# A change to a kernel

A Trainium2 kernel in Tile. Each change is traced through the code before it is run; then its result is given, and at the end why.

## The kernel

This version passes the check below.

~~~python
import math
from contextlib import ExitStack
import concourse.bass as bass
import concourse.tile as tile
from concourse import mybir
from concourse._compat import with_exitstack
from concourse.masks import make_identity
F32 = mybir.dt.float32
F32R = mybir.dt.float32r
AF = mybir.ActivationFunctionType
ALU = mybir.AluOpType
AX = mybir.AxisListType
P = 128
HD = 16
HP = 32
KS = 4 * HD
HG = 4
EPS_LN = 1e-5
EPS = 1e-6
Q_B = 128.0
ROPE_BASE = 10000.0
TWO_PI_HI = 6.28125
TWO_PI_LO = 2.0 * math.pi - 6.28125
ROUND = 1.5 * 2.0**23
SIN_MAX = 3.1415925
@with_exitstack
def xattn_ffn(
    ctx: ExitStack,
    tc: tile.TileContext,
    x: bass.AP,
    ctxT: bass.AP,
    pos: bass.AP,
    wq: bass.AP,
    wkv: bass.AP,
    wout: bass.AP,
    bout: bass.AP,
    wfcT: bass.AP,
    wprojT: bass.AP,
    out: bass.AP,
):
    nc = tc.nc
    B, S, D = x.shape
    C = ctxT.shape[1]
    F = wfcT.shape[1]
    NT = S // P
    NTT = B * NT
    KD, KC, KF = D // P, C // P, F // P
    NH = D // HD
    NG = NH // HG
    NS = 4
    NU = NT * HG // 2
    LEAD = 12
    FIRST = 10
    NES = 4
    VS = HD + 1
    FB = F // 512
    WARM = 24
    XH = 3
    RATE, RATE_END = 1.3, 1.1
    UB = 5
    PSUM = bass.MemoryType.PSUM
    const = ctx.enter_context(tc.tile_pool(name="const", bufs=1))
    big = ctx.enter_context(tc.tile_pool(name="big", bufs=1))
    small = ctx.enter_context(tc.tile_pool(name="small", bufs=4))
    dram = ctx.enter_context(tc.tile_pool(name="dram", bufs=1, space=bass.MemoryType.DRAM))
    x_sb = big.tile([P, NTT, D], F32, name="x_sb")
    wq_sb = big.tile([P, KD, D], F32, name="wq_sb", tag="w0")
    wkv_sb = big.tile([P, KC, 2 * D], F32, name="wkv_sb", tag="w1")
    wout_sb = big.tile([P, KD, D], F32, name="wout_sb")
    bout_sb = const.tile([P, D], F32, name="bout_sb")
    wfc_d = dram.tile([D, F], F32, name="wfc_d")
    wproj_d = dram.tile([F, D], F32, name="wproj_d")
    q_st, k_st = {}, {}
    q_d = [dram.tile([4 * D, S], F32, name=f"q_d{b}") for b in range(B)]
    k_d = [dram.tile([4 * D, S], F32, name=f"k_d{b}") for b in range(B)]
    av_d = [dram.tile([NG * P, S], F32, name=f"av_d{b}") for b in range(B)]
    rden_d = [dram.tile([NH, S], F32, name=f"rden_d{b}") for b in range(B)]
    trig_d = dram.tile([2, B, 2, HD // 2, S], F32, name="trig_d")
    attn = ExitStack()
    apool = attn.enter_context(tc.tile_pool(name="apool", bufs=2))
    ps_s = attn.enter_context(tc.tile_pool(name="ps_s", bufs=3, space=PSUM))
    ps_v = attn.enter_context(tc.tile_pool(name="ps_v", bufs=1, space=PSUM))
    ps_t = attn.enter_context(tc.tile_pool(name="ps_t", bufs=1, space=PSUM))
    ordered = {
        mybir.EngineType.PE,
        mybir.EngineType.DVE,
        mybir.EngineType.Activation,
        mybir.EngineType.SP,
        mybir.EngineType.Pool,
    }
    order = tc.manual_schedule(engines=ordered)
    order.__enter__()
    def load_x(b, t0=0, n=NT):
        nc.sync.dma_start(
            x_sb[:, b * NT + t0 : b * NT + t0 + n, :],
            x[b, t0 * P : (t0 + n) * P, :].rearrange("(t p) d -> p t d", p=P),
        )
    ctx_tiles = {}
    def load_ctx(b):
        ctx_tiles[b] = apool.tile([P, KC, S], F32, name=f"c_sb{b}", tag="c_sb", bufs=1)
        nc.sync.dma_start(ctx_tiles[b], ctxT[b].rearrange("(k p) s -> p k s", p=P))
    def load_columns(dst, w, c0, c1):
        nc.sync.dma_start(dst[:, :, c0:c1], w[:, c0:c1].rearrange("(k p) n -> p k n", p=P))
    NC = HD // 2
    W0 = S // NC
    first_sb = apool.tile([P, D], F32, name="first_sb", tag="low", bufs=1)
    pick = first_sb[:, 0 : 2 * P].rearrange("p (n m) -> p n m", n=2)
    by_chunk, by_row = first_sb[:, 2 * P : 2 * P + NC], first_sb[:, 2 * P + NC : 2 * P + 3 * NC]
    trig_sb = apool.tile([P, 4, B, W0], F32, name="trig_sb", tag="es", bufs=NES)
    def load_pos(queue, b):
        queue.dma_start(
            trig_sb[:, 0, b, :],
            pos[b]
            .rearrange("a (c w) -> (a c) w", c=NC)
            .unsqueeze(0)
            .to_broadcast([P // 2 // NC, 2 * NC, W0]),
        )
    for b in range(B):
        load_pos(nc.scalar, b)
    for t in range(NT):
        load_x(0, t, 1)
    load_ctx(0)
    load_columns(wkv_sb, wkv, 0, P)
    load_columns(wq_sb, wq, 0, P)
    load_columns(wkv_sb, wkv, P, D)
    load_columns(wq_sb, wq, P, D)
    load_columns(wkv_sb, wkv, D, 2 * D)
    load_x(1)
    ones = const.tile([P, P], F32, name="ones")
    nc.gpsimd.memset(ones, 1.0)
    ident = const.tile([P, P], F32, name="ident")
    make_identity(nc, ident)
    mhalf = const.tile([P, NT], F32, name="mhalf")
    nc.gpsimd.memset(mhalf, -0.5)
    row = apool.tile([P, P], F32, name="row", tag="avs", bufs=1)
    r4 = row.rearrange("p (n i c) -> p n i c", n=2, i=4)
    for i in range(4):
        nc.gpsimd.memset(r4[:, :, i, :], ROPE_BASE ** (-i / 4.0))
    col = const.tile([P, 2], F32, name="col")
    nc.gpsimd.memset(col[0 : P // 2, 1:2], math.pi / 2)
    nc.gpsimd.memset(col[P // 2 : P, 1:2], 0.0)
    nc.vector.tensor_tensor(row, row, ident, ALU.mult)
    nc.vector.tensor_reduce(col[:, 0:1], row, AX.X, ALU.add)
    nc.vector.tensor_reduce(by_chunk, ident.rearrange("p (x c) -> p c x", c=NC), AX.X, ALU.add)
    nc.vector.tensor_reduce(by_row, ident.rearrange("p (x c) -> p x c", c=NC), AX.X, ALU.add)
    for n, e, sign in ((0, 0, 1.0), (0, 1, 1.0), (1, 0, -1.0), (1, 1, 1.0)):
        nc.vector.tensor_scalar(
            pick[:, n, :].rearrange("p (h e f) -> p e h f", e=2, f=NC)[:, e],
            by_row[:, n * NC : (n + 1) * NC].unsqueeze(1).to_broadcast([P, P // HD, NC]),
            sign,
            None,
            ALU.mult,
        )
    mparts = []
    for i in range(2):
        mp = apool.tile([P, NT, P], F32, name=f"mparts{i}", tag=f"mparts{i}", bufs=1)
        nc.gpsimd.memset(mp, 0.0)
        mparts.append(mp)
    sel_col = const.tile([P, 2], F32, name="sel_col")
    sel = const.tile([P, 2, P], F32R, name="sel")
    def make_sel():
        nc.vector.tensor_reduce(
            sel_col,
            ident.rearrange("p (h c) -> p h c", h=2)[:, :, 0:4].rearrange(
                "p h (l r) -> p r h l", r=2
            ),
            AX.XY,
            ALU.add,
        )
        for r in range(2):
            nc.vector.tensor_scalar(sel[:, r, :], ones, sel_col[:, r : r + 1], None, ALU.mult)
    VW = NH * VS + HD
    va = []
    for i in range(2):
        va_i = big.tile([P, NT, VW], F32, name=f"va{i}", tag=f"va{i}")
        nc.gpsimd.memset(va_i, 1.0)
        va.append(va_i)
    def rstd(var, scale, eps, n, name):
        r = small.tile([P, n], F32, name=name, tag=f"rstd{n}")
        if prologue[0]:
            nc.vector.tensor_scalar(r, var, eps, None, ALU.add)
            nc.gpsimd.tensor_tensor(r, r, mhalf[:, :n], ALU.pow)
            return r
        nc.gpsimd.tensor_scalar(r, var, scale, eps, ALU.mult, ALU.add)
        nc.gpsimd.tensor_tensor(r, r, mhalf[:, :n], ALU.pow)
        return r
    trig = big.tile([P, 2, 2, S], F32, name="trig", tag="w5")
    def angles(ang, at, turns):
        e = nc.vector
        e.tensor_scalar(ang, at, col[:, 0:1], col[:, 1:2], ALU.mult, ALU.add)
        e.tensor_scalar(turns, ang, 0.5 / math.pi, ROUND, ALU.mult, ALU.add)
        e.tensor_scalar(turns, turns, ROUND, None, ALU.subtract)
        for part in (TWO_PI_HI, TWO_PI_LO):
            e.scalar_tensor_tensor(ang, turns, -part, ang, ALU.mult, ALU.add)
        e.tensor_scalar(ang, ang, SIN_MAX, -SIN_MAX, ALU.min, ALU.max)
    def first_trig():
        at, ang, turns, sines = (trig_sb[:, n, 0, :] for n in range(4))
        angles(ang, at, turns)
        nc.scalar.activation(sines, ang, AF.Sin)
        wide = apool.tile([P, S], F32, name="wide", tag="sl")
        nc.vector.tensor_tensor(
            wide.rearrange("p (c w) -> p c w", c=NC),
            sines.unsqueeze(1).to_broadcast([P, NC, W0]),
            by_chunk.unsqueeze(2).to_broadcast([P, NC, W0]),
            ALU.mult,
        )
        tp = ps_s.tile([P, 2, S], F32, name="trig_p", tag="s")
        for n in range(2):
            product(tp[:, n, :], pick[:, n, :], wide, True, True)
        for n in range(2):
            nc.scalar.copy(trig[:, 0, n, :], tp[:, n, :])
    def trig_tables():
        at, ang, turns, sines = (trig_sb[:, n, 1:B, :] for n in range(4))
        half = P // 2
        angles(ang, at, turns)
        def store():
            nc.scalar.activation(sines, ang, AF.Sin)
            nc.scalar.activation(turns[half:, :], ang[half:, :], AF.Sin, scale=-1.0)
            for n, j, src in ((0, 0, sines), (0, 1, sines), (1, 0, turns), (1, 1, sines)):
                nc.sync.dma_start(
                    trig_d[n, 1:B, j].rearrange("b r (c w) -> (r c) b w", w=W0),
                    src[n * half : (n + 1) * half, :],
                )
        return store
    def load_trig(b):
        for n in range(2):
            nc.sync.dma_start(
                trig[:, b % 2, n, :],
                trig_d[n, b]
                .rearrange("j r t -> (j r) t")
                .unsqueeze(0)
                .to_broadcast([P // HD, HD, S]),
            )
    later = {}, {}
    def put_off(k, f, end=0):
        later[end].setdefault(k, []).append(f)
    def run(k, end=0):
        for f in later[end].pop(k, []):
            f()
    def bank(name, spare=False):
        if spare:
            return ps_v.tile([P, S], F32, name=name, tag="v")
        if prologue[0]:
            return ps_s.tile([P, 2, S], F32, name=name, tag="s")[:, 0, :]
        return ps_t.tile([P, S], F32, name=name, tag="t")
    prologue = [True]
    norms = {}
    def norm1(b, t):
        if t == 0:
            norms[b] = [small.tile([P, NT, 2], F32, name=f"mv1_{b}", tag="mv1")]
        mv = norms[b][0]
        st = small.tile([P, 6], F32, name=f"st1_{b}_{t}", tag="st1")
        nc.vector.bn_stats(st, x_sb[:, b * NT + t, :])
        nc.vector.bn_aggr(mv[:, t, :], st)
        if t == NT - 1:
            norms[b].append(rstd(mv[:, :, 1], 1.0, EPS_LN, NT, f"r1_{b}"))
    xh, xT = {}, {}
    def normed(b, t):
        tt = b * NT + t
        mv, r = norms[b]
        tag, bufs = ("oth", 2) if (b, t) == (0, XH) else ("xh", XH)
        xh[b, t] = apool.tile([P, D], F32, name=f"xh{tt}", tag=tag, bufs=bufs)
        nc.vector.tensor_scalar(
            xh[b, t], x_sb[:, tt, :], mv[:, t, 0:1], r[:, t : t + 1], ALU.subtract, ALU.mult
        )
    def add_bias(b, t):
        nc.gpsimd.tensor_tensor(
            x_sb[:, b * NT + t, :], x_sb[:, b * NT + t, :], bout_sb, ALU.add
        )
    def product(p, w, x, start, stop):
        for j in range(P // HP):
            nc.tensor.matmul(
                p[j * HP : (j + 1) * HP, :],
                w[:, j * HP : (j + 1) * HP],
                x,
                start=start,
                stop=stop,
            )
    class Chore:
        def __init__(self, name, steps, step, post, cost=1.0, ready=0):
            self.name, self.steps, self.step, self.post = name, steps, step, post
            self.cost, self.ready, self.done = cost, ready, 0
            self.spare = False
        def go(self):
            if self.done == 0:
                self.p = bank(self.name, self.spare)
            self.step(self.p, self.done)
            self.done += 1
            return self.done == self.steps
    def tokens(b, t, ready=0):
        def step(tp, _):
            if t == 0:
                xT[b] = big.tile([P, KD, S], F32, name=f"xT{b}", tag="w4")
            for k in range(KD):
                nc.tensor.transpose(
                    tp[:, k * P : (k + 1) * P], xh[b, t][:, k * P : (k + 1) * P], ident
                )
        def post(tp, k):
            put_off(
                k + 1,
                lambda: nc.scalar.copy(
                    xT[b][:, :, t * P : (t + 1) * P], tp.rearrange("p (k n) -> p k n", k=KD)
                ),
            )
            if b > 0 and t + XH < NT:
                put_off(k + 1, lambda: normed(b, t + XH), 1)
        return Chore(f"xtp{b}_{t}", 1, step, post, 0.7, ready)
    stored = set()
    SWAP = [(p // HD) * HD + (p + HD // 2) % HD for p in range(32)]
    def heads(b, n, what):
        name = f"{what}{b}_{n}"
        steps = KD if what == "q" else KC
        def step(p, k):
            src, w = (xT[b], wq_sb) if what == "q" else (ctx_tiles[b], wkv_sb)
            product(p, w[:, k, n * P : (n + 1) * P], src[:, k, :], k == 0, k == steps - 1)
        def post(p, k):
            e = nc.gpsimd
            rot = apool.tile([P, S], F32, name=f"rot_{name}", tag="rot")
            oth = apool.tile([P, S], F32, name=f"oth_{name}", tag="oth")
            tags, bufs = (("xh", "xh"), XH) if name == "k0_1" else (("sh", "sl"), 2)
            high = apool.tile([P, S], F32R, name=f"sh_{name}", tag=tags[0], bufs=bufs)
            low = apool.tile([P, S], F32, name=f"sl_{name}", tag=tags[1], bufs=bufs)
            dst = (q_d if what == "q" else k_d)[b][n * 4 * P : (n + 1) * 4 * P, :]
            rows = dst.rearrange("(p k) s -> k p s", k=4)
            def swap():
                nc.vector.stream_shuffle(oth, rot, SWAP)
                e.tensor_tensor(oth, oth, trig[:, b % 2, 1, :], ALU.mult)
                e.tensor_tensor(rot, rot, trig[:, b % 2, 0, :], ALU.mult)
                e.tensor_tensor(rot, rot, oth, ALU.add)
                e.tensor_copy(high, rot)
                e.tensor_tensor(low, rot, high.bitcast(F32), ALU.subtract)
            def store(part, blocks):
                for i in blocks:
                    nc.sync.dma_start(rows[i], part)
                if part is not high_f:
                    stored.add((b, n, what))
            high_f = high.bitcast(F32)
            hs, ls = PARTS[what]
            put_off(k + 1, lambda: nc.scalar.copy(rot, p))
            put_off(k + 1, swap, 1)
            put_off(k + 4, lambda: store(high_f, hs), 1)
            put_off(k + 5, lambda: store(low, ls), 1)
        return Chore(f"{what}p{name}", steps, step, post)
    PARTS = {"q": ((0, 2), (1, 3)), "k": ((0, 1), (2, 3))}
    def first_heads(what, p):
        keys = what == "k"
        rot = apool.tile([P, S], F32, name=f"rot_{what}", tag="rot")
        oth = apool.tile([P, S], F32, name=f"oth_{what}", tag="oth")
        high = apool.tile([P, S], F32R, name=f"sh_{what}", tag="sh")
        low = apool.tile([P, S], F32, name=f"sl_{what}", tag="sl")
        e = nc.vector
        nc.scalar.copy(rot, p)
        e.tensor_tensor(low, p, trig[:, 0, 0, :], ALU.mult)
        e.stream_shuffle(oth, rot, SWAP)
        e.tensor_tensor(oth, oth, trig[:, 0, 1, :], ALU.mult)
        e.tensor_tensor(rot, low, oth, ALU.add)
        if keys:
            nc.scalar.copy(high, rot)
        else:
            e.tensor_copy(high, rot)
        (nc.gpsimd if keys else e).tensor_tensor(low, rot, high.bitcast(F32), ALU.subtract)
        return high.bitcast(F32), low
    def first_stacks(what, high, low):
        keys = what == "k"
        st = big.tile([P, 2, S], F32R, name=f"{what}_st0", tag=f"{what}_st0")
        (k_st if keys else q_st)[0] = st
        for r in range(2):
            for queue, part, ks in ((nc.sync, high, 0), (nc.scalar, low, 1)):
                for k in PARTS[what][ks]:
                    queue.dma_start(
                        st.bitcast(F32)[k:P:4, r, :], part[r * HP : (r + 1) * HP, :]
                    )
    def second_stacks():
        for what in "kq":
            rows = (q_d if what == "q" else k_d)[0][4 * 2 * HP : 4 * 4 * HP, :].rearrange(
                "(p k) s -> k p s", k=4
            )
            for part, ks in zip(parts[what], PARTS[what]):
                for k in ks:
                    nc.sync.dma_start(rows[k], part[2 * HP : 4 * HP, :])
        load_stacks(1)
    def values(b, t):
        def step(p, k):
            product(
                p,
                ctx_tiles[b][:, k, t * P : (t + 1) * P],
                wkv_sb[:, k, D : 2 * D],
                k == 0,
                k == KC - 1,
            )
        def post(p, k):
            put_off(
                k + 1,
                lambda: nc.scalar.copy(
                    va[b % 2][:, t, 0 : NH * VS].rearrange("p (h d) -> p h d", d=VS)[:, :, 0:HD],
                    p.rearrange("p (h d) -> p h d", d=HD),
                ),
            )
        return Chore(f"vp{b}_{t}", KC, step, post)
    def load_stacks(i):
        b, g = divmod(i, NG)
        r0 = g * HG * KS
        for n, st, d in (("k", k_st, k_d), ("q", q_st, q_d)):
            st[i] = big.tile([P, 2, S], F32R, name=f"{n}_st{i}", tag=f"{n}_st{i % NS}")
            nc.sync.dma_start(
                st[i].bitcast(F32),
                d[b][r0 : r0 + HG * KS, :].rearrange("(r p) s -> p r s", p=P),
            )
    half_rows = [slice(h * KS, (h + 1) * KS) for h in range(2)]
    mx = {}
    mrows = {}
    def logits(i, u):
        t, r = divmod(u, 2)
        lp = ps_s.tile([P, 2, S], F32, name=f"lp{i}_{u}", tag="s")
        for h, rows in enumerate(half_rows):
            nc.tensor.matmul(
                lp[:, h, :],
                q_st[i][rows, r, t * P : (t + 1) * P],
                k_st[i][rows, r, :],
                start=True,
                stop=True,
            )
        return lp
    def maxima(i, u, lp):
        t, r = divmod(u, 2)
        if u == 0:
            mx[i] = small.tile([P, NT, 2, 2], F32, name=f"mx{i}", tag="mx")
        nc.vector.tensor_reduce(mx[i][:, t, :, r], lp, AX.X, ALU.max, negate=True)
        if u == NU - 1:
            mp = mparts[i % 2].rearrange("p t (h c) -> p t h c", h=2)
            high = mp[:, :, :, 0:2]
            nc.vector.tensor_copy(high.bitcast(F32R), mx[i])
            nc.vector.tensor_tensor(
                mp[:, :, :, 2:4].bitcast(F32R), mx[i], high, ALU.subtract
            )
    def place_maxima(i):
        def step(tp, _):
            for t in range(NT):
                nc.tensor.transpose(tp[:, t * P : (t + 1) * P], mparts[i % 2][:, t, :], ident)
        def post(tp, k):
            mrows[i] = apool.tile([P, S], F32R, name=f"mrows{i}", tag="mrows")
            put_off(k + 1, lambda: nc.scalar.copy(mrows[i], tp))
        return Chore(f"mtp{i}", 1, step, post, 0.7)
    def exponentials(i, u):
        c, r = divmod(u, 2)
        sp = ps_s.tile([P, 2, S], F32, name=f"sp{i}_{u}", tag="s")
        for h, rows in enumerate(half_rows):
            nc.tensor.matmul(
                sp[:, h, :],
                k_st[i][rows, r, c * P : (c + 1) * P],
                q_st[i][rows, r, :],
                start=True,
                stop=False,
            )
        for h, rows in enumerate(half_rows):
            nc.tensor.matmul(
                sp[:, h, :], sel[rows, r, :], mrows[i][rows, :], start=False, stop=True
            )
        es = apool.tile([P, 2, S], F32, name=f"es{i}_{u}", tag="es", bufs=NES)
        nc.scalar.activation(es, sp, AF.Exp, scale=1.0 / math.sqrt(HD))
        return es
    def weigh(i, c, es, av):
        b, g = divmod(i, NG)
        for r in range(2):
            for h in range(2):
                j = 2 * r + h
                v0 = (g * HG + j) * VS
                nc.tensor.matmul(
                    av[j * HP : (j + 1) * HP, :],
                    va[b % 2][:, c, v0 : v0 + HP],
                    es[r][:, h, :],
                    start=c == 0,
                    stop=c == NT - 1,
                )
    aT = {}
    def attended(i, av, k):
        b, g = divmod(i, NG)
        n = g // 2
        avs = apool.tile([P, S], F32, name=f"avs{i}", tag="avs", bufs=1)
        nc.scalar.copy(avs, av)
        nc.sync.dma_start(av_d[b][g * P : (g + 1) * P, :], avs)
        if g == 0:
            aT[b] = big.tile([P, KD, S], F32, name=f"aT{b}", tag="aT", bufs=2)
        if g % 2 == 0:
            return
        rows = av_d[b][n * 2 * P : (n + 1) * 2 * P, :].rearrange("(h r) s -> h r s", r=HP)
        W = 2 * HG * S // P
        den = small.tile([P, W], F32, name=f"den{i}", tag="den", bufs=2)
        rec = rden_d[b][n * 2 * HG : (n + 1) * 2 * HG, :]
        def fetch():
            nc.sync.dma_start(den, rows[:, HD, :].rearrange("h (q w) -> h q w", w=W))
            nc.sync.dma_start(aT[b][:, n, :], rows[:, 0:HD, :])
        def invert():
            nc.vector.reciprocal(den, den)
            nc.sync.dma_start(rec.rearrange("h (q w) -> (h q) w", w=W), den)
        def spread():
            rb = big.tile([P, S], F32, name=f"rb{i}", tag="rb")
            nc.sync.dma_start(rb, rec.unsqueeze(1).to_broadcast([2 * HG, HD, S]))
            nc.gpsimd.tensor_tensor(aT[b][:, n, :], aT[b][:, n, :], rb, ALU.mult)
        put_off(k + 2, fetch, 1)
        put_off(k + 6, invert, 1)
        put_off(k + 7, spread, 1)
    def projected(b, t, ready=0):
        def step(p, k):
            product(
                p,
                aT[b][:, k, t * P : (t + 1) * P],
                wout_sb[:, k, :],
                k == 0,
                k == KD - 1,
            )
        tt = b * NT + t
        def post(p, k):
            put_off(
                k + 1, lambda: nc.vector.tensor_tensor(x_sb[:, tt, :], p, x_sb[:, tt, :], ALU.add)
            )
        return Chore(f"op{b}_{t}", KD, step, post, 1.0, ready)
    NW = F // P
    wsums = const.tile([P, 2 * NW], F32, name="wsums")
    gam_fc = const.tile([P, 3], F32, name="gam_fc")
    gam_pr = const.tile([P, 3], F32, name="gam_pr")
    def chunk(c):
        if c < NW:
            k, n = divmod(c, FB)
            rows, cols = slice(k * P, (k + 1) * P), slice(n * 512, (n + 1) * 512)
            return wfcT[rows, cols], wfc_d[rows, cols], gam_fc
        rows = slice((c - NW) * P, (c - NW + 1) * P)
        return wprojT[rows, :], wproj_d[rows, :], gam_pr
    def sum_chunk(c, k):
        w = apool.tile([P, D], F32, name=f"wm{c}", tag="wch", bufs=4)
        nc.sync.dma_start(w, chunk(c)[0])
        put_off(
            k + 4,
            lambda: nc.vector.tensor_reduce(
                wsums[:, c : c + 1], w, AX.X, ALU.add, apply_absolute_value=True
            ),
            1,
        )
    def sign_chunk(c, k):
        w = apool.tile([P, D], F32, name=f"ws{c}", tag="wch", bufs=4)
        src, dst, gam = chunk(c)
        nc.sync.dma_start(w, src)
        low = apool.tile([P, D], F32, name=f"low{c}", tag="low", bufs=1)
        def signs():
            nc.vector.scalar_tensor_tensor(w, w, gam[:, 1:2], low, ALU.is_gt, ALU.subtract)
        put_off(k + 2, lambda: nc.gpsimd.tensor_scalar(low, w, gam[:, 2:3], None, ALU.is_lt), 1)
        put_off(k + 5, signs, 1)
        put_off(k + 6, lambda: nc.sync.dma_start(dst, w), 1)
    def mean_abs(layer, gam):
        total = small.tile([P, 1], F32, name=f"total{layer}", tag="total")
        nc.vector.tensor_reduce(
            total, wsums[:, layer * NW : (layer + 1) * NW], AX.X, ALU.add
        )
        def step(gp, _):
            nc.tensor.matmul(gp[:, 0:1], ones, total, start=True, stop=True)
        def post(gp, k):
            def f():
                nc.vector.tensor_scalar(gam[:, 0:1], gp[:, 0:1], 1.0 / (F * D), None, ALU.mult)
                nc.vector.tensor_scalar(gam[:, 1:2], gam[:, 0:1], EPS, 0.5, ALU.add, ALU.mult)
                nc.vector.tensor_scalar(gam[:, 2:3], gam[:, 1:2], -1.0, None, ALU.mult)
            put_off(k + 1, f)
        return Chore(f"gp{layer}", 1, step, post, 0.3)
    wproj_sb = {}
    def load_second(i):
        for n in "kq":
            f = len(wproj_sb)
            w = big.tile([P, 2, D], F32R, name=f"wproj{f}", tag=f"{n}_st{i % NS}")
            nc.sync.dma_start(
                w.bitcast(F32),
                wproj_d[f * P : (f + 2) * P, :].rearrange("(k p) n -> p k n", p=P),
            )
            for k in range(2):
                wproj_sb[f + k] = w[:, k, :]
    mv1, f1, dT = {}, {}, {}
    def stats(i):
        st = small.tile([P, 6], F32, name=f"st2_{i}", tag="st2")
        mv1[i] = small.tile([P, 2], F32, name=f"mv2_{i}", tag="mv2")
        nc.vector.bn_stats(st, x_sb[:, i, :])
        nc.vector.bn_aggr(mv1[i], st)
        f1[i] = rstd(mv1[i][:, 1:2], 1.0 + EPS, EPS * EPS_LN, 1, f"r_a{i}")
    def prepare(i, pool, tag, bufs=2):
        d = pool.tile([P, D], F32, name=f"d{i}", tag=tag, bufs=bufs)
        nc.vector.tensor_scalar(
            d, x_sb[:, i, :], mv1[i][:, 0:1], f1[i], ALU.subtract, ALU.mult
        )
        return d
    def first_T(i, d, tp):
        b, t = divmod(i, NT)
        if t == 0:
            dT[b] = (
                big.tile([P, KD, S], F32R, name=f"dTh{b}", tag="aT", bufs=2),
                big.tile([P, KD, S], F32R, name=f"dTl{b}", tag=f"va{b % 2}"),
            )
        for k in range(KD):
            nc.tensor.transpose(tp[:, k, :], d[:, k * P : (k + 1) * P], ident)
        def split():
            high, low = (x[:, :, t * P : (t + 1) * P] for x in dT[b])
            nc.scalar.copy(high, tp)
            nc.vector.tensor_tensor(low, tp, high.bitcast(F32), ALU.subtract)
        return split
    def first_chore(t, ready):
        split = []
        def step(p, _):
            split.append(first_T(t, first_d.pop(t), p.rearrange("p (k n) -> p k n", k=KD)))
        return Chore(f"tp_d{t}", 1, step, lambda p, k: put_off(k + 1, split[0]), 0.7, ready)
    n_groups = B * NG
    n_units = n_groups * NU
    k0 = 0
    p = bank("warm")
    for n in range(WARM):
        product(p[:, 0:P], ones, ones, True, True)
    first_trig()
    for t in range(NT):
        norm1(0, t)
    for t in range(NT):
        normed(0, t)
    store_tables = trig_tables()
    make_sel()
    for t in range(NT):
        c = tokens(0, t)
        c.go()
        c.post(c.p, k0)
        k0 += 1
        run(k0)
    parts = {}
    for n in range(2):
        for what in "kq":
            c = heads(0, n, what)
            while not c.go():
                pass
            if n == 0:
                parts[what] = first_heads(what, c.p)
                if what == "q":
                    first_stacks("k", *parts["k"])
                continue
            c.post(c.p, k0)
            k0 += 1
            run(k0)
            if what == "k":
                first_stacks("q", *parts["q"])
            run(k0, 1)
    second_stacks()
    store_tables()
    nc.scalar.activation(
        small.tile([P, 1], F32, name="exp_1", tag="exp_1"), ones[:, 0:1], AF.Exp
    )
    stored.update((0, 0, what) for what in "kq")
    c = values(0, 0)
    while not c.go():
        pass
    c.post(c.p, k0)
    prologue[0] = False
    lps = {}
    fill = [values(0, t) for t in range(1, NT)] + [heads(0, 2, "k")]
    for c in fill[::2]:
        c.spare = True
    for n in range(FIRST + 1):
        k0 += 1
        run(k0)
        if n < FIRST:
            lps[n] = logits(*divmod(n, NU))
        if n > 0:
            maxima(*divmod(n - 1, NU), lps.pop(n - 1))
        run(k0, 1)
        if fill and n > 0:
            if fill[0].go():
                fill[0].post(fill[0].p, k0)
                fill.pop(0)
        if n == NU + 1:
            c = place_maxima(0)
            c.go()
            c.post(c.p, k0)
    assert not fill
    for i in (2, 3):
        load_stacks(i)
    k0 += 1
    for d in later:
        for k in sorted(d):
            d.setdefault(max(k - k0, 0), []).extend(d.pop(k))
    stream = []
    done = FIRST
    for s in range(n_units):
        stream.append(("s", s))
        lead = LEAD + 1 if s < n_units - 3 * NU else LEAD + 3
        for _ in range(2):
            if done < min(s + lead, n_units):
                stream.append(("l", done))
                done += 1
    bursts = [stream[j : j + 3] for j in range(0, len(stream), 3)]
    burst_of = {x: k for k, burst in enumerate(bursts) for x in burst}
    def when(i, u=0):
        return burst_of["s", i * NU + u]
    def prepared(b, ready):
        yield [tokens(b, t, ready) for t in range(NT)] + [
            heads(b, n, w) for n in range(2) for w in "kq"
        ] + [values(b, t) for t in range(NT)]
        yield [heads(b, 2, w) for w in "kq"]
        yield [heads(b, 3, w) for w in "kq"]
    def projections(b):
        return [projected(b, t, when((b + 1) * NG + 2, 4)) for t in range(NT)]
    queue = [heads(0, n, w) for n, w in ((2, "q"), (3, "k"), (3, "q"))]
    queue += sum(prepared(1, when(2)), [])
    a, c2, c3 = prepared(2, when(NG))
    op = projections(0)
    queue += a + op[:2] + c2 + op[2:] + c3
    a, c2, c3 = prepared(3, when(2 * NG))
    queue += a + projections(1) + c2 + c3
    n_prep = len(queue)
    queue += projections(2)
    queue += [first_chore(t, when(n_groups - 2, 2 * t + 1) + 1) for t in range(NT)]
    n_queue = len(queue)
    loads_behind = {
        f"kpk{b}_3": lambda b=b: (load_ctx(b + 1), load_trig(b + 1)) for b in range(B - 1)
    }
    loads_at = {
        (2, 0): lambda: nc.sync.dma_start(bout_sb, bout.to_broadcast([P, D])),
        (3, 0): lambda: nc.sync.dma_start(wout_sb, wout.rearrange("(k p) n -> p k n", p=P)),
        (4, 0): lambda: load_x(2),
        (8, 0): lambda: load_x(3),
    }
    wanted = []
    urgent = []
    due = []
    av, es, first_d = {}, {}, {}
    open_chore = None
    credit = 0.0
    for k, burst in enumerate(bursts):
        run(k)
        for kind, s in burst:
            i, u = divmod(s, NU)
            if kind == "l":
                lp = logits(i, u)
                maxima(i, u, lp)
                if u == NU - 1:
                    urgent.append((k + 1, place_maxima(i)))
                continue
            b, g = divmod(i, NG)
            if u == 6 and 4 <= i + 3 < n_groups:
                wanted.append(i + 3)
            while wanted and {(wanted[0] // NG, wanted[0] % NG // 2, w) for w in "kq"} <= stored:
                load_stacks(wanted.pop(0))
            if (i, u) in loads_at:
                loads_at[i, u]()
            if u % 2 == 0 and (b == 0 and g == 0 or b < 2 and g == 5):
                norm1(b + 1 + (g > 0), u // 2)
            if u % 2 == 0 and u // 2 < XH and (b == 0 and g == 1 or b < 2 and g == 7):
                normed(b + 1 + (g > 1), u // 2)
            if g == 5 and u % 2 == 0:
                add_bias(b, u // 2)
            if u in (2, 6):
                c = 2 * i + u // 4
                if c < 2 * NW:
                    sum_chunk(c, k)
                c -= 18
                if 0 <= c < 2 * NW:
                    sign_chunk(c, k)
            if u == 6 and i in (8, 16):
                urgent.append((k, mean_abs(i // 8 - 1, (gam_fc, gam_pr)[i // 8 - 1])))
            if b == B - 1:
                if g >= NG - NS and u == NU - 1:
                    load_second(i)
                if g == 4 and u == 0:
                    wfc_sb = []
                    for n, tag in enumerate(("w0", "w1", "w4", "w5")):
                        wfc_sb.append(big.tile([P, F], F32R, name=f"wfc{n}", tag=tag))
                        nc.sync.dma_start(wfc_sb[n].bitcast(F32), wfc_d[n * P : (n + 1) * P, :])
                if g == 5 and u < NT:
                    stats(u)
                if g == 6 and u % 2 == 0:
                    first_d[u // 2] = prepare(u // 2, apool, "xh", XH)
            es[u] = exponentials(i, u)
            if u % 2:
                due.append((k + 1, i, u // 2, (es[u - 1], es[u])))
        run(k, 1)
        while due and due[0][0] <= k:
            _, j, c, e = due.pop(0)
            if c == 0:
                av[j] = ps_v.tile([P, S], F32, name=f"av{j}", tag="v")
            weigh(j, c, e, av[j])
            if c == NT - 1:
                put_off(k + 1, lambda j=j, k=k: attended(j, av.pop(j), k + 1))
        credit = min(credit + (RATE if n_queue - len(queue) < n_prep else RATE_END), 3.0)
        used_bank = False
        next_urgent = urgent[0][0] if urgent else 10**6
        g_next = min(
            (burst_of["l", j * NU + NU - 1] + 1
             for j in range(n_groups)
             if ("l", j * NU + NU - 1) in burst_of and burst_of["l", j * NU + NU - 1] + 1 >= k),
            default=10**6,
        )
        next_urgent = min(next_urgent, g_next)
        while True:
            if open_chore is None:
                if urgent and urgent[0][0] <= k:
                    if used_bank:
                        break
                    open_chore = urgent.pop(0)[1]
                    open_chore.urgent = True
                elif queue and queue[0].ready <= k and not used_bank and credit >= queue[0].cost:
                    c = queue[0]
                    if next_urgent <= k or c.steps > 2.2 * (next_urgent - k):
                        break
                    open_chore = queue.pop(0)
                    open_chore.urgent = False
                else:
                    break
            left = open_chore.steps - open_chore.done
            must = open_chore.urgent or next_urgent - k <= 1
            if not must and credit < open_chore.cost:
                break
            credit -= open_chore.cost
            if open_chore.go():
                if open_chore.name in loads_behind:
                    put_off(k + 1, loads_behind[open_chore.name], 1)
                open_chore.post(open_chore.p, k)
                open_chore = None
                used_bank = True
    assert not queue and not urgent and open_chore is None, (len(queue), len(urgent))
    for _, j, c, e in due:
        weigh(j, c, e, av[j])
    left = sorted(later[0].keys() | later[1].keys())
    attended(n_groups - 1, av.pop(n_groups - 1), left[-1])
    for k in left:
        run(k)
        run(k, 1)
    nc.scalar.activation(small.tile([P, 1], F32, name="gelu_1", tag="gelu_1"), ones[:, 0:1], AF.Gelu)
    left = sorted(later[1])
    run(left[0], 1)
    order.__exit__(None, None, None)
    attn.close()
    fpool = ctx.enter_context(tc.tile_pool(name="fpool", bufs=2))
    ps_h = ctx.enter_context(tc.tile_pool(name="ps_h", bufs=2, space=PSUM))
    ps_o = ctx.enter_context(tc.tile_pool(name="ps_o", bufs=1, space=PSUM))
    ps_x = ctx.enter_context(tc.tile_pool(name="ps_x", bufs=1, space=PSUM))
    ps_m = ctx.enter_context(tc.tile_pool(name="ps_m", bufs=1, space=PSUM))
    ones_r = fpool.tile([P, P], F32R, name="ones_r", bufs=1)
    wsum = fpool.tile([P, D], F32, name="wsum", bufs=1)
    hid, parts, acc, fin, outs, opre = {}, {}, {}, {}, {}, {}
    def xbank(name):
        return ps_x.tile([P, KD, P], F32, name=name, tag="x")
    def first(b, f):
        hp = ps_h.tile([P, S], F32, name=f"hp{b}_{f}", tag="h")
        for k in range(KD):
            for half in range(2):
                nc.tensor.matmul(
                    hp,
                    wfc_sb[k][:, f * P : (f + 1) * P],
                    dT[b][half][:, k, :],
                    start=half == 0 and k == 0,
                    stop=half == 1 and k == KD - 1,
                )
        hid[b, f] = fpool.tile([P, S], F32, name=f"h{b}_{f}", tag="h", bufs=3)
        nc.scalar.activation(hid[b, f], hp, AF.Gelu, scale=gam_fc[:, 0:1])
    def split(b, f):
        x = hid.pop((b, f))
        high = fpool.tile([P, S], F32R, name=f"hh{b}_{f}", tag="hh", bufs=UB)
        nc.scalar.copy(high, x)
        low = fpool.tile([P, S], F32R, name=f"hl{b}_{f}", tag="hl", bufs=UB)
        if f == 0:
            acc[b] = [
                fpool.tile([P, S], F32, name=f"acc{n}{b}", tag=f"acc{n}") for n in range(2)
            ]
            nc.scalar.activation(acc[b][1], x, AF.Square)
            nc.vector.tensor_tensor(low, x, high.bitcast(F32), ALU.subtract)
            acc[b].append(x)
        else:
            sq = fpool.tile([P, S], F32, name=f"sq{b}_{f}", tag="sq")
            nc.scalar.activation(sq, x, AF.Square)
            old = acc[b].pop() if f == 1 else acc[b][0]
            nc.vector.tensor_tensor(acc[b][0], old, x, ALU.add)
            nc.vector.tensor_tensor(low, x, high.bitcast(F32), ALU.subtract)
            nc.vector.tensor_tensor(acc[b][1], acc[b][1], sq, ALU.add)
        parts[b, f] = (high, low)
    def second(b, f, t):
        if f == 0 and t == 0:
            outs[b] = [
                ps_o.tile([P, D], F32, name=f"fp{b}_{i}", tag=f"o{i}") for i in range(NT)
            ]
        for half in range(2):
            nc.tensor.matmul(
                outs[b][t],
                parts[b, f][half][:, t * P : (t + 1) * P],
                wproj_sb[f],
                start=half == 0 and f == 0,
                stop=half == 1 and f == KF - 1,
            )
    def column_sums():
        p = ps_m.tile([P, D], F32, name="wsp", tag="m")
        for f in range(KF):
            nc.tensor.matmul(p, ones_r, wproj_sb[f], start=f == 0, stop=f == KF - 1)
        nc.scalar.copy(wsum, p)
    def totals(b):
        p = ps_m.tile([P, 2, NT], F32, name=f"tot{b}", tag="m")
        for n in range(2):
            for t in range(NT):
                nc.tensor.matmul(
                    p[:, n, t : t + 1],
                    acc[b][n][:, t * P : (t + 1) * P],
                    ones[:, 0:1],
                    start=True,
                    stop=True,
                )
        m = small.tile([P, 3, NT], F32, name=f"m{b}", tag="m")
        nc.vector.tensor_scalar(m[:, 0, :], p[:, 0, :], -1.0 / F, None, ALU.mult)
        nc.vector.tensor_scalar(m[:, 1, :], p[:, 1, :], 1.0 / F, None, ALU.mult)
        nc.gpsimd.tensor_tensor(m[:, 2, :], m[:, 0, :], m[:, 0, :], ALU.mult)
        nc.gpsimd.tensor_tensor(m[:, 1, :], m[:, 1, :], m[:, 2, :], ALU.subtract)
        nc.gpsimd.tensor_scalar(m[:, 1, :], m[:, 1, :], 0.0, None, ALU.max)
        r = rstd(m[:, 1, :], 1.0, EPS, NT, f"r_b{b}")
        nc.gpsimd.tensor_tensor(r, r, gam4, ALU.mult)
        fin[b] = (m, r)
    def centered(b, t):
        o = fpool.tile([P, D], F32, name=f"o{b}_{t}", tag="o", bufs=4)
        nc.vector.scalar_tensor_tensor(
            o, wsum, fin[b][0][:, 0, t : t + 1], outs[b][t], ALU.mult, ALU.add
        )
        opre[b, t] = o
    def finish(b, t):
        o = opre.pop((b, t))
        nc.vector.scalar_tensor_tensor(
            o, o, fin[b][1][:, t : t + 1], x_sb[:, b * NT + t, :], ALU.mult, ALU.add
        )
        nc.sync.dma_start(out[b, t * P : (t + 1) * P, :], o)
    ordered = {mybir.EngineType.PE, mybir.EngineType.DVE, mybir.EngineType.Activation}
    with tc.manual_schedule(engines=ordered):
        gam4 = small.tile([P, NT], F32, name="gam4", tag="gam4")
        nc.gpsimd.tensor_scalar(gam4, ones[:, 0:NT], gam_pr[:, 0:1], None, ALU.mult)
        steps = [(b, f) for b in range(B) for f in range(KF)]
        todo = list(steps)
        after = {}
        ds = {}
        hold = 0
        def behind(n, f):
            after.setdefault(n, []).append(f)
        for n, s in enumerate(left[1:]):
            behind(2 + n, lambda s=s: run(s, 1))
        for n in range(len(steps) + 4):
            on = n < len(steps)
            if on:
                b, f = steps[n]
                first(b, f)
                split(b, f)
                if f == KF - 1 and b + 1 < B:
                    behind(n + 1, lambda b=b: totals(b))
            if on and b == 0 and 6 <= f < 6 + NT:
                t = f - 6
                p = xbank(f"op{B - 1}_{t}").rearrange("p k n -> p (k n)")
                for k in range(KD):
                    nc.tensor.matmul(
                        p,
                        aT[B - 1][:, k, t * P : (t + 1) * P],
                        wout_sb[:, k, :],
                        start=k == 0,
                        stop=k == KD - 1,
                    )
                i = (B - 1) * NT + t
                nc.vector.tensor_tensor(x_sb[:, i, :], p, x_sb[:, i, :], ALU.add)
            if on and b + 1 < B:
                at = (10, 11, 13, 14) if b == 0 else (6, 9, 12, 14)
                for t in range(NT):
                    i = (b + 1) * NT + t
                    if f == at[t] - 4:
                        stats(i)
                    elif f == at[t] - 2:
                        ds[i] = prepare(i, fpool, "d")
                    elif f == at[t]:
                        first_T(i, ds.pop(i), xbank(f"tp_d{i}"))()
            if n == 3:
                nc.vector.tensor_copy(ones_r, ones)
            if n == 7:
                column_sums()
            count = 0
            while todo and count < 2 and n >= hold:
                sb, sf = todo[0]
                m = sb * KF + sf
                if on and n - m < 2:
                    break
                if sb == B - 1 and sf >= KF - 2:
                    break
                todo.pop(0)
                count += 1
                for t in range(NT):
                    second(sb, sf, t)
                if sf == KF - 1:
                    hold = n + 3
                    for t in range(NT):
                        behind(n, lambda b=sb, t=t: centered(b, t))
                        behind(n + 1 + t, lambda b=sb, t=t: finish(b, t))
                    break
            for x in after.pop(n, []):
                x()
            if not on and len(todo) == 2:
                break
        for n in sorted(after):
            for x in after[n]:
                x()
        for t in range(NT):
            for sb, sf in todo:
                second(sb, sf, t)
            if t == 0:
                totals(B - 1)
            centered(B - 1, t)
            if t > 0:
                finish(B - 1, t - 1)
        finish(B - 1, NT - 1)
def kernel(
    x,
    ctx_1024,
    fside_BxSx2_0,
    L0_xattn_Wq,
    L0_xattn_Wkv,
    L0_xattn_Wout,
    L0_xattn_bout,
    L0_ffn_w_fc,
    L0_ffn_w_proj,
):
    import numpy as np
    import concourse.bacc as bacc
    from concourse.bass_utils import run_bass_kernel_spmd
    D = np.shape(x)[-1]
    def by_pair(w):
        w = np.asarray(w)
        w = w.reshape(w.shape[0], D // HD, 2, 4, 2).transpose(0, 1, 4, 3, 2)
        return w.reshape(w.shape[0], D)
    wkv = np.asarray(L0_xattn_Wkv)
    arrays = {
        "x": np.asarray(x),
        "ctxT": np.asarray(ctx_1024).transpose(0, 2, 1),
        "pos": np.asarray(fside_BxSx2_0).transpose(0, 2, 1),
        "wq": by_pair(L0_xattn_Wq),
        "wkv": np.concatenate([by_pair(wkv[:, :D]), wkv[:, D:]], axis=1),
        "wout": np.asarray(L0_xattn_Wout),
        "bout": np.asarray(L0_xattn_bout).reshape(1, D),
        "wfcT": np.asarray(L0_ffn_w_fc).T,
        "wprojT": np.asarray(L0_ffn_w_proj).T,
    }
    arrays = {f"in_{k}": np.ascontiguousarray(a) for k, a in arrays.items()}
    nc = bacc.Bacc("TRN2", target_bir_lowering=False, num_devices=1)
    args = [
        nc.dram_tensor(k, a.shape, mybir.dt.from_np(a.dtype), kind="ExternalInput").ap()
        for k, a in arrays.items()
    ]
    args.append(nc.dram_tensor("out", np.shape(x), F32, kind="ExternalOutput").ap())
    with tile.TileContext(nc) as tc:
        xattn_ffn(tc, *args)
    r = run_bass_kernel_spmd(nc, [arrays], core_ids=[0])
    return r.results[0]["out"]
~~~

## The check

Each version is built for the chip and then run in the instruction-level simulator with its race detector on. The run must end, and the outputs must be finite and agree with the reference within bounds. A version can fail by a data race, a semaphore race, a deadlock, NaN or inf, wrong values, a read of memory that it has not written, or a refusal by the build. The simulator fills memory that was never written with NaN and refuses most reads of bytes that still belong to an earlier tile. Tile gives a tile its slot at its first write; tiles of one tag take their slots in the order in which the code first writes them, while other ready work may be reordered; a deadlock over slots is found when the kernel is built. The race detector takes semaphore waits and drains, with what follows from them, as order. Queue order serves between TensorE's matmuls and transposes, except in the row-tile case below; on another engine it does not order a compute instruction's write after an earlier compute instruction's read, whatever the distance. It also counts as data races, when nothing orders them, two engines on one PSUM bank and 32-partition quadrant, reads included; two matmuls from different row tiles of one tiling mode into one bank and quadrant; and two Pool instructions in which different Q7 cores both read or both write the same 16 partitions, the cores being counted from each operand's start partition. A wait on an engine's compute instruction covers its earlier compute instructions. Most reads of SBUF or PSUM bytes last written under another tensor's name are refused, padding included.

## Change 1, to the kernel above

~~~diff
--- before.py
+++ after.py
@@ -153,20 +153,19 @@
         )
     mparts = []
     for i in range(2):
-        mp = apool.tile([P, NT, P], F32, name=f"mparts{i}", tag=f"mparts{i}", bufs=1)
+        mp = apool.tile([P, P], F32, name=f"mparts{i}", tag=f"mparts{i}", bufs=1)
         nc.gpsimd.memset(mp, 0.0)
         mparts.append(mp)
     sel_col = const.tile([P, 2], F32, name="sel_col")
     sel = const.tile([P, 2, P], F32R, name="sel")
+    mask = const.tile([P, NT], F32, name="mask")
     def make_sel():
-        nc.vector.tensor_reduce(
-            sel_col,
-            ident.rearrange("p (h c) -> p h c", h=2)[:, :, 0:4].rearrange(
-                "p h (l r) -> p r h l", r=2
-            ),
-            AX.XY,
-            ALU.add,
-        )
+        rows = ident.rearrange("p (h c) -> p h c", h=2)[:, :, 0 : 4 * NT]
+        for dst, view in (
+            (sel_col, rows.rearrange("p h (r c) -> p r h c", r=2)),
+            (mask, rows.rearrange("p h (c t) -> p t h c", t=NT)),
+        ):
+            nc.vector.tensor_reduce(dst, view, AX.XY, ALU.add)
         for r in range(2):
             nc.vector.tensor_scalar(sel[:, r, :], ones, sel_col[:, r : r + 1], None, ALU.mult)
     VW = NH * VS + HD
@@ -427,19 +426,26 @@
             mx[i] = small.tile([P, NT, 2, 2], F32, name=f"mx{i}", tag="mx")
         nc.vector.tensor_reduce(mx[i][:, t, :, r], lp, AX.X, ALU.max, negate=True)
         if u == NU - 1:
-            mp = mparts[i % 2].rearrange("p t (h c) -> p t h c", h=2)
-            high = mp[:, :, :, 0:2]
+            mp = mparts[i % 2].rearrange("p (h c) -> p h c", h=2)[:, :, 0 : 4 * NT]
+            high, low = (
+                mp.rearrange("p h (r l t) -> p l t h r", r=2, l=2)[:, n] for n in range(2)
+            )
             nc.vector.tensor_copy(high.bitcast(F32R), mx[i])
-            nc.vector.tensor_tensor(
-                mp[:, :, :, 2:4].bitcast(F32R), mx[i], high, ALU.subtract
-            )
+            nc.vector.tensor_tensor(low.bitcast(F32R), mx[i], high, ALU.subtract)
     def place_maxima(i):
         def step(tp, _):
-            for t in range(NT):
-                nc.tensor.transpose(tp[:, t * P : (t + 1) * P], mparts[i % 2][:, t, :], ident)
+            nc.tensor.transpose(tp[:, 0:P], mparts[i % 2], ident)
         def post(tp, k):
             mrows[i] = apool.tile([P, S], F32R, name=f"mrows{i}", tag="mrows")
-            put_off(k + 1, lambda: nc.scalar.copy(mrows[i], tp))
+            put_off(
+                k + 1,
+                lambda: nc.gpsimd.tensor_tensor(
+                    mrows[i].rearrange("p (t n) -> p t n", t=NT),
+                    tp[:, 0:P].unsqueeze(1).to_broadcast([P, NT, P]),
+                    mask.unsqueeze(2).to_broadcast([P, NT, P]),
+                    ALU.mult,
+                ),
+            )
         return Chore(f"mtp{i}", 1, step, post, 0.7)
     def exponentials(i, u):
         c, r = divmod(u, 2)
~~~

### Trace

1. The hunks in order.
   - `mparts{i}` shrinks from `[P, NT, P]` to `[P, P]` in `apool`, one buffer per tag, still cleared by `nc.gpsimd.memset(mp, 0.0)`.
   - A new `mask` of `[P, NT]` is taken from `const`.
   - `make_sel` now reduces two views of `ident`, into `sel_col` and into `mask`; the loop that fills `sel` stays.
   - `maxima` writes its high and low parts at new columns of `mparts`.
   - `place_maxima` makes one transpose into `tp[:, 0:P]` instead of `NT` transposes. Its put-off copy changes from `nc.scalar.copy(mrows[i], tp)` to a `nc.gpsimd.tensor_tensor` over `mrows[i]`, `tp` and `mask`.
   - No semaphore is written by hand and no pool tag is renamed.

2. Sizes first. `u` takes the values 2 and 6 inside a group, and `t, r = divmod(u, 2)` with `NU = NT * HG // 2 = 2 * NT`. The four transposes and the `[P, S]` PSUM bank of 512 fp32 go with `NT = 4`, `S = 512`, `NU = 8`. Space: `mparts` falls from 2048 to 512 bytes per partition, twice, while `mask` adds 16 bytes before padding. The total goes down, so no space question remains.

3. Is the new `rows` view well formed? `ident.rearrange("p (h c) -> p h c", h=2)` is `[128, 2, 64]`, and `0 : 4 * NT` keeps 16 columns per half. For `sel_col`, `p h (r c) -> p r h c` with `r=2` gives `[128, 2, 2, 8]`, reduced over the last two axes to `[128, 2]`. Partition 0 gives r=0, partition 7 gives r=0, partition 8 gives r=1, partition 15 gives r=1, and partition 16 matches no kept column, so both sums are 0. Partitions 64 to 79 repeat this for the second half.

4. For `mask`, `p h (c t) -> p t h c` with `t=NT` gives `[128, 4, 2, 4]`, reduced to `[128, 4]`. Partition 0 sets t=0, partition 5 sets t=1, partition 15 sets t=3, partition 79 sets t=3, and partition 20 sets none. Who writes `mask` before its first read? `make_sel()` is called in the prologue, before any `place_maxima`, and `nc.vector.tensor_reduce(dst, view, AX.XY, ALU.add)` covers all of its bytes. `ident` was written by `make_identity` earlier. Both reads and writes are SBUF on VectorE, which is legal.

5. Do `maxima`'s new columns agree with those rows? `mp` is `[128, 2, 16]`, and `p h (r l t) -> p l t h r` puts column `64h + 8r + 4l + t` at index (l, t, h, r). `[:, n]` leaves `[128, 4, 2, 2]` in the order t, h, r, which is the shape of `mx[i]`.
   - First element: t=0, h=0, r=0, high, column 0.
   - Middle: t=1, h=0, r=1, low, column 8 + 4 + 1 = 13.
   - Last: t=3, h=1, r=1, low, column 64 + 8 + 4 + 3 = 79.

   High and low columns never meet. In row 13 `sel_col` selects r=1 and `mask` selects t=1, as they should. The access has a partition step and three free dimensions, and both operands are in SBUF on VectorE.

6. Could columns 16 to 63 and 80 to 127 of `mparts` be read before they are written? The single transpose reads all 128 columns. `nc.gpsimd.memset(mp, 0.0)` covers the whole smaller tile, so those columns hold zero, and later groups write only the 32 live columns again.

7. Next is the transpose, `nc.tensor.transpose(tp[:, 0:P], mparts[i % 2], ident)`. It is a 128 by 128 fp32 input from SBUF, and the output is 512 bytes of one PSUM bank. `tp` columns 128 to 511 stay unwritten by this chore. Does anything read them? The consumer reads only `tp[:, 0:P]`, so no stale columns enter.

8. Arithmetic of the consumer: `tp[row, n]` is the part for token n of tile t at row (h, r, l, t). Broadcasting over the t axis and multiplying by `mask` leaves that row nonzero only in columns `t*128 .. t*128+127` of `mrows`. The matmul `sel[rows, r, :]` against `mrows[i][rows, :]` sums high and low for one r and each token. For t=2, columns 256 to 383 pick up only rows with t=2, two per (h, r). The intended values come out right, so the layout by itself is no fault.

9. Now the operands' memories in the consumer: `nc.gpsimd.tensor_tensor(mrows[i]..., tp[:, 0:P].unsqueeze(1).to_broadcast([P, NT, P]), mask..., ALU.mult)`. Where does `tp` live? `Chore.go` sets `self.p = bank(self.name, self.spare)`. `place_maxima(0)` is made after `prologue[0] = False`, and `spare` is set only on `fill[::2]`, so `bank` reaches `return ps_t.tile([P, S], F32, name=name, tag="t")`. `ps_t` is opened with `space=PSUM`. Every later `place_maxima(i)` goes through `urgent` and the same `bank`.

10. May that engine read it? The Trainium skill's PSUM page states that GpSimd has no PSUM read or write port and that any GpSimd op with a PSUM operand fails the BIR verifier. The engine is named explicitly as `nc.gpsimd`, not left for the scheduler to choose, so nothing can move the multiply to VectorE or ScalarE. No line copies `tp` to SBUF first: `post(tp, k)` passes the bank straight into the lambda.

11. Is the lambda really traced? For group 0, at `n == NU + 1 = 9` the chore's `post` does `put_off(k0 + 1, ...)`, and `run(k0)` at n = 10 emits it; `range(FIRST + 1)` reaches 10. So the instruction exists on every build, independent of schedule.

12. Other Pool instructions for comparison: `swap` works on `rot`, `oth`, `high`, `low`, all `apool` tiles filled by `nc.scalar.copy(rot, p)`; `totals` moves `p` into `m` with VectorE before its Pool steps. The new multiply is the only Pool instruction fed from a PSUM bank.

13. Could another failure come earlier? A slot deadlock could come from a changed order of first writes or from a later release. `mrows` is still first written in the put-off step and `ps_t`'s bank is still released by it, on an engine that takes instructions in the same code order; no cycle shows. Races would be seen only in a simulation after the build.

14. Weighing: the shapes, row layout, mask and initial contents hold. The certain fault is the Pool multiply reading `tp` in PSUM, which the hardware rules do not allow and which is met while the kernel is built. The forecast is a refusal by the build.

Verdict before the run: the build refuses it (chance of passing: 2 in 100).

### Result

The version was refused by the build.

~~~text
ValueError: I-586 (InstTensorTensor): ins[0], tensor 'mtp0_583', is in PSUM, which the Pool engine (nc.gpsimd) cannot read or write, and the compiler refuses it. Issue this instruction on nc.vector or nc.scalar, or give it a tensor in SBUF
  line 1051, in kernel: xattn_ffn(tc, *args)
  line 665, in xattn_ffn: run(k0)
  line 238, in run: f()
  line 442, in <lambda>: lambda: nc.gpsimd.tensor_tensor(
~~~

## Why change 1 failed

Another version passed the same check. Against the failing version (the hunks that bear on the fault; 7 others are left out):

~~~diff
--- before.py
+++ after.py
@@ -153,26 +153,29 @@
         )
     mparts = []
     for i in range(2):
-        mp = apool.tile([P, P], F32, name=f"mparts{i}", tag=f"mparts{i}", bufs=1)
+        mp = apool.tile([P, NT, P], F32, name=f"mparts{i}", tag=f"mparts{i}", bufs=1)
         nc.gpsimd.memset(mp, 0.0)
         mparts.append(mp)
     sel_col = const.tile([P, 2], F32, name="sel_col")
     sel = const.tile([P, 2, P], F32R, name="sel")
-    mask = const.tile([P, NT], F32, name="mask")
     def make_sel():
-        rows = ident.rearrange("p (h c) -> p h c", h=2)[:, :, 0 : 4 * NT]
-        for dst, view in (
-            (sel_col, rows.rearrange("p h (r c) -> p r h c", r=2)),
-            (mask, rows.rearrange("p h (c t) -> p t h c", t=NT)),
-        ):
-            nc.vector.tensor_reduce(dst, view, AX.XY, ALU.add)
+        nc.vector.tensor_reduce(
+            sel_col,
+            ident.rearrange("p (h c) -> p h c", h=2)[:, :, 0:4].rearrange(
+                "p h (l r) -> p r h l", r=2
+            ),
+            AX.XY,
+            ALU.add,
+        )
         for r in range(2):
             nc.vector.tensor_scalar(sel[:, r, :], ones, sel_col[:, r : r + 1], None, ALU.mult)
     VW = NH * VS + HD
     va = []
     for i in range(2):
         va_i = big.tile([P, NT, VW], F32, name=f"va{i}", tag=f"va{i}")
-        nc.gpsimd.memset(va_i, 1.0)
+        by_head = va_i[:, :, 0 : NH * VS].rearrange("p t (h d) -> p t h d", d=VS)
+        nc.gpsimd.memset(by_head[:, :, :, HD:VS], 1.0)
+        nc.gpsimd.memset(va_i[:, :, NH * VS : VW], 0.0)
         va.append(va_i)
     def rstd(var, scale, eps, n, name):
         r = small.tile([P, n], F32, name=name, tag=f"rstd{n}")
@@ -426,26 +431,19 @@
             mx[i] = small.tile([P, NT, 2, 2], F32, name=f"mx{i}", tag="mx")
         nc.vector.tensor_reduce(mx[i][:, t, :, r], lp, AX.X, ALU.max, negate=True)
         if u == NU - 1:
-            mp = mparts[i % 2].rearrange("p (h c) -> p h c", h=2)[:, :, 0 : 4 * NT]
-            high, low = (
-                mp.rearrange("p h (r l t) -> p l t h r", r=2, l=2)[:, n] for n in range(2)
-            )
+            mp = mparts[i % 2].rearrange("p t (h c) -> p t h c", h=2)
+            high = mp[:, :, :, 0:2]
             nc.vector.tensor_copy(high.bitcast(F32R), mx[i])
-            nc.vector.tensor_tensor(low.bitcast(F32R), mx[i], high, ALU.subtract)
+            nc.vector.tensor_tensor(
+                mp[:, :, :, 2:4].bitcast(F32R), mx[i], high, ALU.subtract
+            )
     def place_maxima(i):
         def step(tp, _):
-            nc.tensor.transpose(tp[:, 0:P], mparts[i % 2], ident)
+            for t in range(NT):
+                nc.tensor.transpose(tp[:, t * P : (t + 1) * P], mparts[i % 2][:, t, :], ident)
         def post(tp, k):
             mrows[i] = apool.tile([P, S], F32R, name=f"mrows{i}", tag="mrows")
-            put_off(
-                k + 1,
-                lambda: nc.gpsimd.tensor_tensor(
-                    mrows[i].rearrange("p (t n) -> p t n", t=NT),
-                    tp[:, 0:P].unsqueeze(1).to_broadcast([P, NT, P]),
-                    mask.unsqueeze(2).to_broadcast([P, NT, P]),
-                    ALU.mult,
-                ),
-            )
+            put_off(k + 1, lambda: nc.scalar.copy(mrows[i], tp))
         return Chore(f"mtp{i}", 1, step, post, 0.7)
     def exponentials(i, u):
         c, r = divmod(u, 2)
~~~

The build stops at the put-off lambda in `place_maxima`: `lambda: nc.gpsimd.tensor_tensor(`, whose first input is `tp[:, 0:P].unsqueeze(1).to_broadcast([P, NT, P])`. `tp` is the chore's bank. `place_maxima(0)` is made when `prologue[0]` is already False and without `spare`, so `bank` returns a tile of `ps_t`, opened with `space=PSUM`.

`Chore.post` hands that bank on with no copy to SBUF. At `n == NU + 1` the chore's `post` puts the multiply off to `k0 + 1`, and the next trip's `run(k0)` emits the multiply, as the traceback shows through `run` and `<lambda>`. The message names `ins[0]`, tensor `mtp0_583`, the first group's bank.

The deciding rule is in the message and agrees with the Trainium skill's PSUM page: GpSimd has no PSUM port, and an op with such an operand is refused. The engine is written out, so no scheduler choice could move it.

In the repair, `put_off(k + 1, lambda: nc.scalar.copy(mrows[i], tp))` removes the fault: ScalarE may read PSUM. With the per-tile transposes and the wider `mparts` back, no `mask` multiply is needed. That cures the fault and does not merely silence the check. The single-transpose layout went away with it, so its values are not run.

On a chip. The build refuses this version, so no program exists and nothing reaches a chip.

The trace in hindsight. Steps 9 to 11 decided it: the bank is in PSUM, the engine is written as `nc.gpsimd`, and the lambda is emitted for group 0 at n = 10.

Step 2 is false in "`u` takes the values 2 and 6 inside a group": with its own `NU = 8`, u runs 0 to 7, and 2 and 6 are only the values at which `if u in (2, 6):` issues the chunk work.

Step 12 is false in "all `apool` tiles filled by `nc.scalar.copy(rot, p)`": that copy fills only `rot`; `stream_shuffle` writes `oth`, and Pool writes `high` and `low`.

`S = 512` and `NT = 4` are inferred, as the shapes are not printed. The refusal settles the operand question; the mask arithmetic of steps 3 to 8 and the slots and races of step 13 stay not run.

To carry over. When a change moves a PSUM evacuation from `nc.scalar` to `nc.gpsimd`, trace each operand back to the pool that gave its tile, since the Pool engine cannot read PSUM even where layout and arithmetic hold.
